# A change to a kernel

A Trainium2 kernel in Tile for eight cores. Each change is traced through the code before it is run; then its result is given, and at the end why.

## The inputs

From the reference program:

~~~python
kernel_name = 'mk_vit_tower_postln_d1_tok_img1024_r4_4dbc27'
~~~

The reference program's inputs, by name, type and shape, before any split over the cores:

~~~text
x: bfloat16 [8, 3, 256, 256]
L0_tok_scharr: bfloat16 [2, 1, 3, 3]
L0_attn_Wq: bfloat16 [256, 256]
L0_attn_bq: bfloat16 [256]
L0_attn_Wk: bfloat16 [256, 256]
L0_attn_bk: bfloat16 [256]
L0_attn_Wv: bfloat16 [256, 256]
L0_attn_bv: bfloat16 [256]
L0_ffn_Wr: bfloat16 [256, 8]
L0_ffn_W1: bfloat16 [8, 256, 1024]
L0_ffn_W2: bfloat16 [8, 1024, 256]
~~~

## The kernel

This version passes the check below.

~~~python
from concourse import mybir
import concourse.bass as bass
ALU = mybir.AluOpType
ACT = mybir.ActivationFunctionType
AX = mybir.AxisListType
ET = mybir.EngineType
F32, F16, BF16 = mybir.dt.float32, mybir.dt.float16, mybir.dt.bfloat16
U32 = mybir.dt.uint32
GROUP = [list(range(8))]
CORES = ("core_a", "core_b", "hbm")
ST = 107
NS = 3 * ST
CAP = 320
EPS = 1e-5
NEG = -1.0e30
def _gray_scale():
    import numpy as np
    w = np.array([0.2989, 0.587, 0.114])
    best = None
    for m in range(1024, 2048):
        beta = w[1] / m
        q = w / beta
        sh = np.array([2.0 ** max(0, int(np.floor(np.log2(2047 / v)))) for v in q])
        n = np.round(q * sh) / sh
        err = np.max(np.abs(n * beta / w - 1))
        if best is None or err < best[0]:
            best = (err, n, beta)
    return best[1], best[2]
GN, GB = _gray_scale()
def input_shard_spec():
    return {
        "x": (CORES, None, None, None),
        "L0_ffn_W1": (CORES, None, None),
        "L0_ffn_W2": (CORES, None, None),
    }
def kernel(tc, ins, outs):
    with tc.sbuf_pool(name="sb", bufs=1) as sb, tc.psum_pool(name="ps", bufs=1) as ps, \
            tc.manual_schedule(engines={ET.PE, ET.DVE, ET.Activation, ET.Pool}):
        _body(tc, tc.nc, ins, outs[0], sb, ps)
def _body(tc, nc, ins, out, sb, ps):
    x = ins["x"]
    v, s, g, pe = nc.vector, nc.scalar, nc.gpsimd, nc.tensor
    def T(name, shape, dt=F32):
        return sb.tile(shape, dt, name=name, tag=name)
    def bank(i, shape, name, dt=F32):
        return ps.tile(shape, dt, name=name, tag=f"bank{i}")
    xt = [T(f"xt{n}", [128, 3, 256], BF16) for n in range(2)]
    xv = x[0].rearrange("c (n p) w -> n p c w", p=128)
    ksc = T("ksc", [128, 18], BF16)
    nc.scalar.dma_start(out=xt[0][:], in_=xv[0])
    nc.sync.dma_start(out=ksc[:], in_=ins["L0_tok_scharr"].rearrange("a b c d -> (b a c d)").unsqueeze(0).broadcast_to((128, 18)))
    nc.sync.dma_start(out=xt[1][:], in_=xv[1])
    W = {}
    for k in ("Wq", "Wk", "Wv"):
        W[k] = T(k, [128, 2, 256], BF16)
    wr = T("wr", [128, 2, 8], BF16)
    bqc = T("bqc", [128, 2], BF16)
    bvc = T("bvc", [128, 2], BF16)
    nc.sync.dma_start(out=wr[:], in_=ins["L0_ffn_Wr"].rearrange("(k p) e -> p k e", p=128))
    for k in ("Wk", "Wq", "Wv"):
        nc.sync.dma_start(out=W[k][:], in_=ins["L0_attn_" + k].rearrange("(k p) d -> p k d", p=128))
    nc.sync.dma_start(out=bqc[:], in_=ins["L0_attn_bq"].rearrange("(k p) -> p k", p=128))
    nc.sync.dma_start(out=bvc[:], in_=ins["L0_attn_bv"].rearrange("(k p) -> p k", p=128))
    w1 = T("w1", [128, 2, 1024], BF16)
    nc.sync.dma_start(out=w1[:], in_=ins["L0_ffn_W1"][0].rearrange("(k p) f -> p k f", p=128))
    w2 = T("w2", [128, 8, 256], BF16)
    nc.sync.dma_start(out=w2[:], in_=ins["L0_ffn_W2"][0].rearrange("(k p) d -> p k d", p=128))
    ohs = T("ohs", [128, 2, 8], BF16)
    oha = T("oha", [128, 8, 2, 8], BF16)
    tb = [T(f"tb{i}", [128, 256], BF16) for i in range(2)]
    rows = [T(f"rows{i}", [128, 8, 256], BF16) for i in range(2)]
    eo = [T(f"eo{t}", [128, 256], BF16) for t in range(3)]
    ea = [T(f"ea{t}", [128, 8, 256], BF16) for t in range(3)]
    ob = [T(f"ob{i}", [128, 256], BF16) for i in range(2)]
    oa = [T(f"oa{i}", [128, 8, 256], BF16) for i in range(2)]
    with tc.collective(replica_groups=GROUP, sems=8,
                       shared_outs=[oha[:]] + [b[:] for b in rows + ea + oa]) as cc:
        sems = list(cc.sems)
        def bcast(dst, src, pat):
            sem = sems.pop(0)
            inc = cc.remote_dma_broadcast_einops(dst[:], src[:], remote_sem=sem, repeat=pat)
            cc.wait_inc(sem, inc, acquire=[dst[:]])
        zz = T("zz", [128, 512], BF16)
        v.memset(zz[:], 0.0)
        dact = T("dact", [128, 1])
        s.activation(dact[:], zz[:, 0:1], ACT.Exp)
        dif = T("dif", [128, 130], F16)
        g.iota(dif[:], [[-1, 130]], base=2, channel_multiplier=1, allow_small_or_imprecise_dtypes=True)
        idif = T("idif", [128, 128], F16)
        g.iota(idif[:], [[-1, 128]], base=0, channel_multiplier=1, allow_small_or_imprecise_dtypes=True)
        G = [T(f"G{n}", [128, 258], F16) for n in range(2)]
        for n in range(2):
            g.memset(G[n][:, 0:1], 0.0)
            g.memset(G[n][:, 257:258], 0.0)
        dgr = T("dgr", [128, 3, 128], F16)
        for c in range(3):
            v.tensor_scalar(dgr[:, c, :], idif[:], 0.0, float(GN[c]), ALU.is_equal, ALU.mult)
        dm = T("dm", [128, 3, 130], F16)
        for dy in range(3):
            v.tensor_scalar(dm[:, dy, :], dif[:], float(dy), None, ALU.is_equal)
        ones = T("ones", [128, 128], BF16)
        v.memset(ones[:], 1.0)
        idb = T("idb", [128, 128], BF16)
        v.tensor_scalar(idb[:], idif[:], 0.0, None, ALU.is_equal)
        negm = T("negm", [128, 128], BF16)
        v.tensor_scalar(negm[:], idif[:], 0.0, NEG, ALU.is_lt, ALU.mult)
        id16 = T("id16", [128, 128], F16)
        v.tensor_scalar(id16[:], idif[:], 0.0, None, ALU.is_equal)
        ext = T("ext", [128, 2, 264], F16)
        v.memset(ext[:], -1.0 / 256)
        for k in range(2):
            v.tensor_scalar(ext[:, k, k * 128:(k + 1) * 128], id16[:], -1.0 / 256, None, ALU.add)
        iota8 = T("iota8", [128, 8], U32)
        g.iota(iota8[:], [[1, 8]], base=0, channel_multiplier=0)
        ustr = T("ustr", [128, 128], BF16)
        v.tensor_scalar(ustr[:], idif[:], 0.0, None, ALU.is_lt)
        iotas = T("iotas", [128, NS], F16)
        g.iota(iotas[:], [[1, NS]], base=-1000, channel_multiplier=0, allow_small_or_imprecise_dtypes=True)
        cst = T("cst", [128, 8, 3])
        g.iota(cst[:], [[384, 8], [ST, 3]], base=-1536, channel_multiplier=1, allow_small_or_imprecise_dtypes=True)
        nhalf = T("nhalf", [128, 1])
        g.memset(nhalf[:], -0.5)
        for t in range(3):
            g.memset(eo[t][96:128, :], 0.0)
        pid = v.partition_id()
        dum = bank(5, [128, 512], "dum")
        for _ in range(7):
            pe.matmul(dum[:], lhsT=zz[:, 0:128], rhs=zz[:], start=True, stop=True)
        gp = bank(0, [128, 2, 256], "gp")
        for n in range(2):
            for c in range(3):
                pe.matmul(gp[:, n, :], lhsT=dgr[:, c, :], rhs=xt[n][:, c, :], start=(c == 0), stop=(c == 2))
        kf = T("kf", [128, 18])
        v.tensor_copy(kf[:], ksc[:])
        B = [T(f"B{dx}", [128, 2, 130], F16) for dx in range(3)]
        def tap(dx, o, dy):
            return kf[:, o * 9 + dy * 3 + dx: o * 9 + dy * 3 + dx + 1]
        for dx in range(3):
            for o in range(2):
                s.activation(B[dx][:, o, :], dm[:, 0, :], ACT.Copy, scale=tap(dx, o, 0))
            if dx < 2:
                s.activation(G[dx][:, 1:257], gp[:, dx, :], ACT.Copy, scale=0.5 * float(GB))
        for dx in range(3):
            for o in range(2):
                for dy in (1, 2):
                    v.scalar_tensor_tensor(B[dx][:, o, :], dm[:, dy, :], tap(dx, o, dy), B[dx][:, o, :], ALU.mult, ALU.add)
        cps = bank(6, [128, 16], "cps")
        for k in range(2):
            pe.matmul(cps[:, 0:8], lhsT=ones[:], rhs=wr[:, k, :], start=(k == 0), stop=(k == 1))
        hT = T("hT", [128, 2, 256], F16)
        cv = [bank(1 + h, [128, 2, 2, 128], f"cv{h}") for h in range(2)]
        def conv(h):
            for d in range(2):
                for dx in range(3):
                    pe.matmul(cv[h][:, d, :, :], lhsT=G[h][:, d * 128 + dx: d * 128 + dx + 128],
                              rhs=B[dx][:, :, 1:129], start=(dx == 0), stop=False)
                for dx in range(3):
                    c, u = (127, 0) if h == 0 else (0, 129)
                    pe.matmul(cv[h][:, d, :, c:c + 1], lhsT=G[1 - h][:, d * 128 + dx: d * 128 + dx + 128],
                              rhs=B[dx][:, :, u:u + 1], start=False, stop=(dx == 2))
                with nc.allow_low_precision(reason="sum of two magnitudes, rounded once to fp16"):
                    v.tensor_reduce(hT[:, d, h * 128:(h + 1) * 128], cv[h][:, d, :, :].rearrange("p o s -> p s o"),
                                    AX.X, ALU.add, apply_absolute_value=True)
        conv(0)
        mps = bank(3, [128, 2, 256], "mps")
        for a in range(2):
            for k in range(2):
                pe.matmul(mps[:, a, :], lhsT=W["Wq"][:, k, a * 128:(a + 1) * 128], rhs=W["Wk"][:, k, :], start=(k == 0), stop=(k == 1))
        for a in range(2):
            for k in range(2):
                pe.matmul(cps[:, 8 + a:9 + a], lhsT=W["Wk"][:, k, a * 128:(a + 1) * 128], rhs=bqc[:, k:k + 1], start=(k == 0), stop=(k == 1))
        M = T("M", [128, 2, 256], F16)
        s.activation(M[:], mps[:], ACT.Copy, scale=1.0 / 16)
        cq = T("cq", [128, 2])
        s.activation(cq[:], cps[:, 8:10], ACT.Copy, scale=1.0 / 16)
        for k in range(2):
            v.scalar_tensor_tensor(ext[:, k, 256:264], cps[:, 0:8], -1.0 / 256, wr[:, k, :], ALU.mult, ALU.add)
        conv(1)
        wvt = T("wvt", [128, 2, 264], F16)
        for a in range(2):
            wp = bank(4 + 3 * a, [128, 264], f"wp{a}")
            for k in range(2):
                pe.matmul(wp[:], lhsT=W["Wv"][:, k, a * 128:(a + 1) * 128], rhs=ext[:, k, :], start=(k == 0), stop=(k == 1))
            s.copy(wvt[:, a, :], wp[:])
        bvr = T("bvr", [128, 2, 128], BF16)
        for k in range(2):
            g.tensor_copy(bvr[:, k, :], bvc[:, k:k + 1].broadcast_to((128, 128)))
        bvps = bank(6, [128, 264], "bvps")
        for k in range(2):
            pe.matmul(bvps[:], lhsT=bvr[:, k, :], rhs=ext[:, k, :], start=(k == 0), stop=(k == 1))
        bve = T("bve", [128, 264])
        gps = [bank(0, [128, 2, 128], "gps0"), bank(5, [128, 2, 128], "gps1")]
        GT = [T(f"GT{i}", [128, 2, 128], F16) for i in range(2)]
        V = [T(f"V{i}", [128, 264], F16) for i in range(2)]
        vps = [bank(3, [128, 264], "vps0"), bank(4, [128, 264], "vps1")]
        sp = [bank(1, [128, 128], "sp0"), bank(2, [128, 256], "sp1")]
        z = [bank(7, [128, 264], "z0"), bank(1, [128, 264], "z1")]
        pt = [bank(6, [128, 1, 128], "pt0"), bank(0, [128, 2, 128], "pt1")]
        nm = [T(f"nm{i}", [128, 1]) for i in range(2)]
        P = [T(f"P{i}", [128, 128 * (i + 1)], F16) for i in range(2)]
        rs = [T(f"rs{i}", [128, 1]) for i in range(2)]
        ri = [T(f"ri{i}", [128, 1]) for i in range(2)]
        dg = [T(f"dg{i}", [128, 128], F16) for i in range(2)]
        PT = [T(f"PT{i}", [128, i + 1, 128], F16) for i in range(2)]
        sl = [slice(0, 128), slice(128, 256)]
        def a_gt(i):
            for a in range(2):
                for k in range(2):
                    pe.matmul(gps[i][:, a, :], lhsT=M[:, k, sl[a]], rhs=hT[:, k, sl[i]], start=(k == 0), stop=(k == 1))
            s.activation(GT[i][:, 0, :], gps[i][:, 0, :], ACT.Identity, bias=cq[:, 0:1])
            v.tensor_scalar(GT[i][:, 1, :], gps[i][:, 1, :], cq[:, 1:2], None, ALU.add)
        def a_v(i):
            for k in range(2):
                pe.matmul(vps[i][:], lhsT=hT[:, k, sl[i]], rhs=wvt[:, k, :], start=(k == 0), stop=(k == 1))
            v.tensor_tensor(V[i][:], vps[i][:], bve[:], ALU.add)
        def a_s(i):
            pe.matmul(sp[i][:, sl[i]], lhsT=idb[:], rhs=negm[:], start=True, stop=False) if i == 0 else None
            for k in range(2):
                pe.matmul(sp[i][:], lhsT=GT[i][:, k, :], rhs=hT[:, k, :128 * (i + 1)], start=(i == 1 and k == 0), stop=(i == 0 and k == 1))
            if i == 1:
                pe.matmul(sp[i][:, sl[i]], lhsT=idb[:], rhs=negm[:], start=False, stop=True)
            v.tensor_reduce(nm[i][:], sp[i][:], AX.X, ALU.max, negate=True)
            s.activation(P[i][:], sp[i][:], ACT.Exp, bias=nm[i][:], accum_out=rs[i][:])
        def a_n(i):
            v.reciprocal(ri[i][:], rs[i][:])
            v.tensor_scalar(dg[i][:], id16[:], ri[i][:], None, ALU.mult)
        def a_r(i):
            for k in range(2):
                pe.matmul(z[i][:], lhsT=hT[:, k, sl[i]], rhs=ext[:, k, :], start=(k == 0), stop=False)
        def a_pv(i):
            for k in range(i + 1):
                pe.matmul(pt[i][:, k, :], lhsT=P[i][:, sl[k]], rhs=dg[i][:], start=True, stop=True)
            s.copy(PT[i][:], pt[i][:])
            for k in range(i + 1):
                pe.matmul(z[i][:], lhsT=PT[i][:, k, :], rhs=V[k][:], start=False, stop=(k == i))
        mx = [T(f"mx{i}", [128, 8]) for i in range(2)]
        ix = [T(f"ix{i}", [128, 8], U32) for i in range(2)]
        def a_route(i):
            v.max(mx[i][:], z[i][:, 256:264])
            v.max_index(ix[i][:], mx[i][:], z[i][:, 256:264])
            v.tensor_tensor(ohs[:, i, :], iota8[:], ix[i][:, 0:1].broadcast_to((128, 8)), ALU.is_equal)
        a_gt(0)
        a_s(0)
        s.copy(bve[:], bvps[:])
        a_v(0)
        a_gt(1)
        a_n(0)
        a_s(1)
        a_r(0)
        a_pv(0)
        a_v(1)
        a_n(1)
        a_r(1)
        a_route(0)
        s.copy(tb[0][:], z[0][:, 0:256])
        bcast(rows[0], tb[0], "R p f -> S p R f")
        a_pv(1)
        a_route(1)
        bcast(oha, ohs, "R p n f -> S p R n f")
        s.copy(tb[1][:], z[1][:, 0:256])
        bcast(rows[1], tb[1], "R p f -> S p R f")
        pp = bank(5, [128, 16, 8], "pp")
        ohf = oha[:].rearrange("p r n e -> p (r n) e")
        pe.matmul(pp[:], lhsT=ustr[:], rhs=ohf, start=True, stop=False)
        for j in range(15):
            pe.matmul(pp[:, j + 1:, :], lhsT=ones[:], rhs=ohf[:, j:j + 1, :].broadcast_to((128, 15 - j, 8)), start=False, stop=(j == 14))
        zc = [T(f"zc{i}", [128, 256]) for i in range(2)]
        mv = [T(f"mv{i}", [128, 2]) for i in range(2)]
        ve = [T(f"ve{i}", [128, 1]) for i in range(2)]
        rstd = [T(f"rstd{i}", [128, 1]) for i in range(2)]
        nb = [T(f"nb{i}", [128, 1]) for i in range(2)]
        lr = [T(f"lr{i}", [128, 8]) for i in range(2)]
        for i in range(2):
            s.copy(zc[i][:], z[i][:, 0:256])
            s.copy(lr[i][:], z[i][:, 256:264])
        for i in range(2):
            st = T(f"st{i}", [128, 6])
            v.bn_stats(st[:], zc[i][:])
            v.bn_aggr(mv[i][:], st[:])
            v.tensor_scalar(ve[i][:], mv[i][:, 1:2], EPS, None, ALU.add)
        sv = T("sv", [128, 16, 1])
        v.scalar_tensor_tensor(sv[:], ohf[:, :, bass.ds(pid, 1)], -1000.0, pp[:, :, bass.ds(pid, 1)], ALU.mult, ALU.add)
        einT = T("einT", [128, 2, NS], BF16)
        ep = [bank(3 + d, [128, NS], f"ep{d}") for d in range(2)]
        order = [2 * r for r in range(8)] + [2 * r + 1 for r in range(8)]
        for m, j in enumerate(order):
            sel = T(f"sel{j}", [128, NS], F16)
            v.tensor_scalar(sel[:], iotas[:], sv[:, j, :], None, ALU.is_equal)
            for d in range(2):
                pe.matmul(ep[d][:], lhsT=rows[j % 2][:, j // 2, sl[d]], rhs=sel[:], start=(m == 0), stop=(m == 15))
        v.tensor_copy(einT[:, 0, :], ep[0][:])
        s.copy(einT[:, 1, :], ep[1][:])
        pm = T("pm", [128, 2, 8])
        v.tensor_tensor(pm[:], pp[:, bass.ds(pid * 2, 2), :], ohs[:], ALU.mult)
        po = T("po", [128, 2])
        v.tensor_reduce(po[:], pm[:], AX.X, ALU.add)
        idxf = T("idxf", [128, 2])
        for i in range(2):
            v.tensor_copy(idxf[:, i:i + 1], ix[i][:, 0:1])
        drop = T("drop", [128, 2])
        v.tensor_scalar(drop[:], po[:], float(CAP), None, ALU.is_ge)
        code = T("code", [128, 2])
        v.scalar_tensor_tensor(code[:], drop[:], 1000.0, po[:], ALU.mult, ALU.add)
        v.tensor_scalar(code[:], code[:], 383.0, -1536.0, ALU.min, ALU.add)
        v.scalar_tensor_tensor(code[:], idxf[:], 384.0, code[:], ALU.mult, ALU.add)
        fac = T("fac", [128, 2])
        v.tensor_scalar(fac[:], drop[:], 1.0, None, ALU.add)
        dcode = T("dcode", [128, 2, 128], F16)
        for i in range(2):
            v.tensor_scalar(dcode[:, i, :], id16[:], code[:, i:i + 1], None, ALU.mult)
        crow = bank(5, [128, 2, 128], "crow")
        cr = T("cr", [128, 256], F16)
        for t in range(3):
            hf = T(f"hf{t}", [128, 8, ST], BF16)
            ts = slice(t * ST, (t + 1) * ST)
            for q in range(2):
                hp = bank((0, 2, 6)[(2 * t + q) % 3], [128, 4, ST], f"hp{t}{q}")
                for f4 in range(4):
                    f = 4 * q + f4
                    for d in range(2):
                        pe.matmul(hp[:, f4, :], lhsT=w1[:, d, f * 128:(f + 1) * 128], rhs=einT[:, d, ts], start=(d == 0), stop=(d == 1))
                if q == 0:
                    s.activation(hf[:, 0:4, :], hp[:], ACT.Relu)
                else:
                    v.tensor_scalar(hf[:, 4:8, :], hp[:], 0.0, None, ALU.max)
            if t == 0:
                for i in range(2):
                    pe.matmul(crow[:, i, :], lhsT=ones[:], rhs=dcode[:, i, :], start=True, stop=True)
                s.copy(cr[:], crow[:])
            op = bank((7, 1, 7)[t], [128, 256], f"op{t}")
            for f in range(8):
                pe.matmul(op[:ST, :], lhsT=hf[:, f, :], rhs=w2[:, f, :], start=(f == 0), stop=(f == 7))
            s.copy(eo[t][:ST, :], op[:ST, :])
            bcast(ea[t], eo[t], "R p f -> S p R f")
            if t == 0:
                for i in range(2):
                    g.tensor_tensor(rstd[i][:], ve[i][:], nhalf[:], ALU.pow)
                    v.tensor_scalar(nb[i][:], mx[i][:, 0:1], rstd[i][:], -1.0, ALU.mult, ALU.mult)
            selt = {}
        for t in range(3):
            for e in range(8):
                q = T(f"st_{e}_{t}", [128, 256], F16)
                v.tensor_scalar(q[:], cr[:], cst[:, e, t:t + 1], None, ALU.is_equal)
                selt[e, t] = q
        pmax = [T(f"pmax{i}", [128, 1]) for i in range(2)]
        tf = [T(f"tf{i}", [128, 256]) for i in range(2)]
        ve2 = [T(f"ve2{i}", [128, 1]) for i in range(2)]
        for i in range(2):
            ex = T(f"ex{i}", [128, 8])
            es = T(f"es{i}", [128, 1])
            s.activation(ex[:], lr[i][:], ACT.Exp, bias=nb[i][:], scale=rstd[i][:], accum_out=es[:])
            s.activation(tf[i][:], zc[i][:], ACT.Copy, scale=fac[:, i:i + 1])
            v.reciprocal(pmax[i][:], es[:])
            v.tensor_scalar(ve2[i][:], ve[i][:], EPS, None, ALU.mult)
        yp = [bank(3 + i, [128, 256], f"yp{i}") for i in range(2)]
        for t in range(3):
            for i in range(2):
                for e in range(8):
                    pe.matmul(yp[i][:], lhsT=selt[e, t][:ST, sl[i]], rhs=ea[t][:ST, e, :],
                              start=(t == 0 and e == 0), stop=(t == 2 and e == 7))
        ov = out.rearrange("b (n p) f -> n p b f", p=128)
        z2 = [T(f"z2{i}", [128, 256]) for i in range(2)]
        zv = [T(f"zv{i}", [128, 2]) for i in range(2)]
        zs = [T(f"zs{i}", [128, 6]) for i in range(2)]
        zr = [T(f"zr{i}", [128, 1]) for i in range(2)]
        for i in range(2):
            v.scalar_tensor_tensor(z2[i][:], yp[i][:], pmax[i][:], tf[i][:], ALU.mult, ALU.add)
            v.bn_stats(zs[i][:], z2[i][:])
            v.bn_aggr(zv[i][:], zs[i][:])
            v.tensor_scalar(zr[i][:], zv[i][:, 1:2], ve2[i][:], None, ALU.add)
            g.tensor_tensor(zr[i][:], zr[i][:], nhalf[:], ALU.pow)
            v.tensor_scalar(ob[i][:], z2[i][:], zv[i][:, 0:1], zr[i][:], ALU.subtract, ALU.mult)
            bcast(oa[i], ob[i], "R p f -> S p R f")
        for i in range(2):
            (nc.sync, nc.scalar)[i].dma_start(out=ov[i], in_=oa[i][:])
~~~

## The check

Each version is built for the chip and then run in the instruction-level simulator with its race detector on. The run must end, and the outputs must be finite and agree with the reference within bounds. A version can fail by a data race, a semaphore race, a deadlock, NaN or inf, wrong values, a read of memory that it has not written, or a refusal by the build. The simulator fills memory that was never written with NaN and refuses most reads of bytes that still belong to an earlier tile. Tile gives a tile its slot at its first write; tiles of one tag take their slots in the order in which the code first writes them, while other ready work may be reordered; a deadlock over slots is found when the kernel is built.

## Change 1, to the kernel above

~~~diff
--- before.py
+++ after.py
@@ -47,8 +47,8 @@
     xt = [T(f"xt{n}", [128, 3, 256], BF16) for n in range(2)]
     xv = x[0].rearrange("c (n p) w -> n p c w", p=128)
     ksc = T("ksc", [128, 18], BF16)
-    nc.scalar.dma_start(out=xt[0][:], in_=xv[0])
-    nc.sync.dma_start(out=ksc[:], in_=ins["L0_tok_scharr"].rearrange("a b c d -> (b a c d)").unsqueeze(0).broadcast_to((128, 18)))
+    nc.sync.dma_start(out=xt[0][:], in_=xv[0])
+    nc.scalar.dma_start(out=ksc[:], in_=ins["L0_tok_scharr"].rearrange("a b c d -> (b a c d)").unsqueeze(0).broadcast_to((128, 18)))
     nc.sync.dma_start(out=xt[1][:], in_=xv[1])
     W = {}
     for k in ("Wq", "Wk", "Wv"):
@@ -81,9 +81,16 @@
             inc = cc.remote_dma_broadcast_einops(dst[:], src[:], remote_sem=sem, repeat=pat)
             cc.wait_inc(sem, inc, acquire=[dst[:]])
         zz = T("zz", [128, 512], BF16)
-        v.memset(zz[:], 0.0)
+        g.memset(zz[:], 0.0)
         dact = T("dact", [128, 1])
-        s.activation(dact[:], zz[:, 0:1], ACT.Exp)
+        v.memset(dact[:], 0.0)
+        s.activation(dact[:], dact[:], ACT.Exp)
+        wn = [0]
+        def warm(n, b, cols=512):
+            wn[0] += 1
+            dum = bank(b, [128, 512], f"dum{wn[0]}")
+            for _ in range(n):
+                pe.matmul(dum[:, :cols], lhsT=zz[:, 0:128], rhs=zz[:, :cols], start=True, stop=True)
         dif = T("dif", [128, 130], F16)
         g.iota(dif[:], [[-1, 130]], base=2, channel_multiplier=1, allow_small_or_imprecise_dtypes=True)
         idif = T("idif", [128, 128], F16)
@@ -92,28 +99,56 @@
         for n in range(2):
             g.memset(G[n][:, 0:1], 0.0)
             g.memset(G[n][:, 257:258], 0.0)
+        dm = T("dm", [128, 3, 130], F16)
         dgr = T("dgr", [128, 3, 128], F16)
+        for dy in range(3):
+            v.tensor_scalar(dm[:, dy, :], dif[:], float(dy), None, ALU.is_equal)
         for c in range(3):
             v.tensor_scalar(dgr[:, c, :], idif[:], 0.0, float(GN[c]), ALU.is_equal, ALU.mult)
-        dm = T("dm", [128, 3, 130], F16)
-        for dy in range(3):
-            v.tensor_scalar(dm[:, dy, :], dif[:], float(dy), None, ALU.is_equal)
+        kf = T("kf", [128, 18])
+        v.tensor_copy(kf[:], ksc[:])
+        warm(5, 5)
+        gp = [bank(0, [128, 256], "gp0"), bank(7, [128, 256], "gp1")]
+        for n in range(2):
+            for c in range(3):
+                pe.matmul(gp[n][:], lhsT=dgr[:, c, :], rhs=xt[n][:, c, :], start=(c == 0), stop=(c == 2))
+            if n == 0:
+                warm(1, 5)
+        B = [T(f"B{dx}", [128, 2, 130], F16) for dx in range(3)]
+        BP = [[T(f"BP{dx}{k}", [128, 2, 130], F16) for k in range(2)] for dx in range(3)]
+        def tap(dx, o, dy):
+            return kf[:, o * 9 + dy * 3 + dx: o * 9 + dy * 3 + dx + 1]
+        for dx in range(3):
+            for o in range(2):
+                s.activation(BP[dx][0][:, o, :], dm[:, 0, :], ACT.Copy, scale=tap(dx, o, 0))
+            if dx < 2:
+                s.activation(G[dx][:, 1:257], gp[dx][:], ACT.Copy, scale=0.5 * float(GB))
+            for o in range(2):
+                g.tensor_scalar(BP[dx][1][:, o, :], dm[:, 2, :], tap(dx, o, 2), None, ALU.mult)
+            for o in range(2):
+                v.tensor_scalar(B[dx][:, o, :], dm[:, 1, :], tap(dx, o, 1), None, ALU.mult)
+        for dx in range(3):
+            for k in range(2):
+                v.tensor_tensor(B[dx][:], B[dx][:], BP[dx][k][:], ALU.add)
         ones = T("ones", [128, 128], BF16)
-        v.memset(ones[:], 1.0)
+        g.memset(ones[:], 1.0)
+        id16 = T("id16", [128, 128], F16)
+        v.tensor_scalar(id16[:], idif[:], 0.0, None, ALU.is_equal)
+        ext = T("ext", [128, 2, 264], F16)
+        g.memset(ext[:], -1.0 / 256)
+        for k in range(2):
+            v.tensor_scalar(ext[:, k, k * 128:(k + 1) * 128], id16[:], -1.0 / 256, None, ALU.add)
         idb = T("idb", [128, 128], BF16)
         v.tensor_scalar(idb[:], idif[:], 0.0, None, ALU.is_equal)
         negm = T("negm", [128, 128], BF16)
         v.tensor_scalar(negm[:], idif[:], 0.0, NEG, ALU.is_lt, ALU.mult)
-        id16 = T("id16", [128, 128], F16)
-        v.tensor_scalar(id16[:], idif[:], 0.0, None, ALU.is_equal)
-        ext = T("ext", [128, 2, 264], F16)
-        v.memset(ext[:], -1.0 / 256)
+        ustr = T("ustr", [128, 128], BF16)
+        v.tensor_scalar(ustr[:], idif[:], 0.0, None, ALU.is_lt)
+        bvr = T("bvr", [128, 2, 128], BF16)
         for k in range(2):
-            v.tensor_scalar(ext[:, k, k * 128:(k + 1) * 128], id16[:], -1.0 / 256, None, ALU.add)
+            g.tensor_copy(bvr[:, k, :], bvc[:, k:k + 1].broadcast_to((128, 128)))
         iota8 = T("iota8", [128, 8], U32)
         g.iota(iota8[:], [[1, 8]], base=0, channel_multiplier=0)
-        ustr = T("ustr", [128, 128], BF16)
-        v.tensor_scalar(ustr[:], idif[:], 0.0, None, ALU.is_lt)
         iotas = T("iotas", [128, NS], F16)
         g.iota(iotas[:], [[1, NS]], base=-1000, channel_multiplier=0, allow_small_or_imprecise_dtypes=True)
         cst = T("cst", [128, 8, 3])
@@ -122,31 +157,18 @@
         g.memset(nhalf[:], -0.5)
         for t in range(3):
             g.memset(eo[t][96:128, :], 0.0)
-        pid = v.partition_id()
-        dum = bank(5, [128, 512], "dum")
-        for _ in range(7):
-            pe.matmul(dum[:], lhsT=zz[:, 0:128], rhs=zz[:], start=True, stop=True)
-        gp = bank(0, [128, 2, 256], "gp")
-        for n in range(2):
-            for c in range(3):
-                pe.matmul(gp[:, n, :], lhsT=dgr[:, c, :], rhs=xt[n][:, c, :], start=(c == 0), stop=(c == 2))
-        kf = T("kf", [128, 18])
-        v.tensor_copy(kf[:], ksc[:])
-        B = [T(f"B{dx}", [128, 2, 130], F16) for dx in range(3)]
-        def tap(dx, o, dy):
-            return kf[:, o * 9 + dy * 3 + dx: o * 9 + dy * 3 + dx + 1]
-        for dx in range(3):
-            for o in range(2):
-                s.activation(B[dx][:, o, :], dm[:, 0, :], ACT.Copy, scale=tap(dx, o, 0))
-            if dx < 2:
-                s.activation(G[dx][:, 1:257], gp[:, dx, :], ACT.Copy, scale=0.5 * float(GB))
-        for dx in range(3):
-            for o in range(2):
-                for dy in (1, 2):
-                    v.scalar_tensor_tensor(B[dx][:, o, :], dm[:, dy, :], tap(dx, o, dy), B[dx][:, o, :], ALU.mult, ALU.add)
         cps = bank(6, [128, 16], "cps")
         for k in range(2):
             pe.matmul(cps[:, 0:8], lhsT=ones[:], rhs=wr[:, k, :], start=(k == 0), stop=(k == 1))
+        mps = bank(3, [128, 2, 256], "mps")
+        for a in range(2):
+            for k in range(2):
+                pe.matmul(mps[:, a, :], lhsT=W["Wq"][:, k, a * 128:(a + 1) * 128], rhs=W["Wk"][:, k, :], start=(k == 0), stop=(k == 1))
+        for a in range(2):
+            for k in range(2):
+                pe.matmul(cps[:, 8 + a:9 + a], lhsT=W["Wk"][:, k, a * 128:(a + 1) * 128], rhs=bqc[:, k:k + 1], start=(k == 0), stop=(k == 1))
+        M = T("M", [128, 2, 256], F16)
+        cq = T("cq", [128, 2])
         hT = T("hT", [128, 2, 256], F16)
         cv = [bank(1 + h, [128, 2, 2, 128], f"cv{h}") for h in range(2)]
         def conv(h):
@@ -162,33 +184,22 @@
                     v.tensor_reduce(hT[:, d, h * 128:(h + 1) * 128], cv[h][:, d, :, :].rearrange("p o s -> p s o"),
                                     AX.X, ALU.add, apply_absolute_value=True)
         conv(0)
-        mps = bank(3, [128, 2, 256], "mps")
-        for a in range(2):
-            for k in range(2):
-                pe.matmul(mps[:, a, :], lhsT=W["Wq"][:, k, a * 128:(a + 1) * 128], rhs=W["Wk"][:, k, :], start=(k == 0), stop=(k == 1))
-        for a in range(2):
-            for k in range(2):
-                pe.matmul(cps[:, 8 + a:9 + a], lhsT=W["Wk"][:, k, a * 128:(a + 1) * 128], rhs=bqc[:, k:k + 1], start=(k == 0), stop=(k == 1))
-        M = T("M", [128, 2, 256], F16)
         s.activation(M[:], mps[:], ACT.Copy, scale=1.0 / 16)
-        cq = T("cq", [128, 2])
         s.activation(cq[:], cps[:, 8:10], ACT.Copy, scale=1.0 / 16)
         for k in range(2):
             v.scalar_tensor_tensor(ext[:, k, 256:264], cps[:, 0:8], -1.0 / 256, wr[:, k, :], ALU.mult, ALU.add)
-        conv(1)
         wvt = T("wvt", [128, 2, 264], F16)
-        for a in range(2):
-            wp = bank(4 + 3 * a, [128, 264], f"wp{a}")
-            for k in range(2):
-                pe.matmul(wp[:], lhsT=W["Wv"][:, k, a * 128:(a + 1) * 128], rhs=ext[:, k, :], start=(k == 0), stop=(k == 1))
-            s.copy(wvt[:, a, :], wp[:])
-        bvr = T("bvr", [128, 2, 128], BF16)
-        for k in range(2):
-            g.tensor_copy(bvr[:, k, :], bvc[:, k:k + 1].broadcast_to((128, 128)))
+        bve = T("bve", [128, 264])
+        wps = [bank(4, [128, 264], "wp0"), bank(7, [128, 264], "wp1")]
         bvps = bank(6, [128, 264], "bvps")
-        for k in range(2):
-            pe.matmul(bvps[:], lhsT=bvr[:, k, :], rhs=ext[:, k, :], start=(k == 0), stop=(k == 1))
-        bve = T("bve", [128, 264])
+        def a_w():
+            for a in range(2):
+                for k in range(2):
+                    pe.matmul(wps[a][:], lhsT=W["Wv"][:, k, a * 128:(a + 1) * 128], rhs=ext[:, k, :], start=(k == 0), stop=(k == 1))
+                s.copy(wvt[:, a, :], wps[a][:])
+            for k in range(2):
+                pe.matmul(bvps[:], lhsT=bvr[:, k, :], rhs=ext[:, k, :], start=(k == 0), stop=(k == 1))
+            s.copy(bve[:], bvps[:])
         gps = [bank(0, [128, 2, 128], "gps0"), bank(5, [128, 2, 128], "gps1")]
         GT = [T(f"GT{i}", [128, 2, 128], F16) for i in range(2)]
         V = [T(f"V{i}", [128, 264], F16) for i in range(2)]
@@ -240,12 +251,13 @@
             v.max_index(ix[i][:], mx[i][:], z[i][:, 256:264])
             v.tensor_tensor(ohs[:, i, :], iota8[:], ix[i][:, 0:1].broadcast_to((128, 8)), ALU.is_equal)
         a_gt(0)
+        conv(1)
         a_s(0)
-        s.copy(bve[:], bvps[:])
-        a_v(0)
         a_gt(1)
+        a_w()
         a_n(0)
         a_s(1)
+        a_v(0)
         a_r(0)
         a_pv(0)
         a_v(1)
@@ -257,27 +269,15 @@
         a_pv(1)
         a_route(1)
         bcast(oha, ohs, "R p n f -> S p R n f")
+        pid = v.partition_id()
         s.copy(tb[1][:], z[1][:, 0:256])
         bcast(rows[1], tb[1], "R p f -> S p R f")
+        warm(4, 2)
         pp = bank(5, [128, 16, 8], "pp")
         ohf = oha[:].rearrange("p r n e -> p (r n) e")
         pe.matmul(pp[:], lhsT=ustr[:], rhs=ohf, start=True, stop=False)
         for j in range(15):
             pe.matmul(pp[:, j + 1:, :], lhsT=ones[:], rhs=ohf[:, j:j + 1, :].broadcast_to((128, 15 - j, 8)), start=False, stop=(j == 14))
-        zc = [T(f"zc{i}", [128, 256]) for i in range(2)]
-        mv = [T(f"mv{i}", [128, 2]) for i in range(2)]
-        ve = [T(f"ve{i}", [128, 1]) for i in range(2)]
-        rstd = [T(f"rstd{i}", [128, 1]) for i in range(2)]
-        nb = [T(f"nb{i}", [128, 1]) for i in range(2)]
-        lr = [T(f"lr{i}", [128, 8]) for i in range(2)]
-        for i in range(2):
-            s.copy(zc[i][:], z[i][:, 0:256])
-            s.copy(lr[i][:], z[i][:, 256:264])
-        for i in range(2):
-            st = T(f"st{i}", [128, 6])
-            v.bn_stats(st[:], zc[i][:])
-            v.bn_aggr(mv[i][:], st[:])
-            v.tensor_scalar(ve[i][:], mv[i][:, 1:2], EPS, None, ALU.add)
         sv = T("sv", [128, 16, 1])
         v.scalar_tensor_tensor(sv[:], ohf[:, :, bass.ds(pid, 1)], -1000.0, pp[:, :, bass.ds(pid, 1)], ALU.mult, ALU.add)
         einT = T("einT", [128, 2, NS], BF16)
@@ -290,6 +290,20 @@
                 pe.matmul(ep[d][:], lhsT=rows[j % 2][:, j // 2, sl[d]], rhs=sel[:], start=(m == 0), stop=(m == 15))
         v.tensor_copy(einT[:, 0, :], ep[0][:])
         s.copy(einT[:, 1, :], ep[1][:])
+        zc = [T(f"zc{i}", [128, 256]) for i in range(2)]
+        mv = [T(f"mv{i}", [128, 2]) for i in range(2)]
+        ve = [T(f"ve{i}", [128, 1]) for i in range(2)]
+        rstd = [T(f"rstd{i}", [128, 1]) for i in range(2)]
+        nb = [T(f"nb{i}", [128, 1]) for i in range(2)]
+        lr = [T(f"lr{i}", [128, 8]) for i in range(2)]
+        for i in range(2):
+            s.copy(zc[i][:], z[i][:, 0:256])
+            s.copy(lr[i][:], z[i][:, 256:264])
+        for i in range(2):
+            st = T(f"st{i}", [128, 6])
+            v.bn_stats(st[:], zc[i][:])
+            v.bn_aggr(mv[i][:], st[:])
+            v.tensor_scalar(ve[i][:], mv[i][:, 1:2], EPS, None, ALU.add)
         pm = T("pm", [128, 2, 8])
         v.tensor_tensor(pm[:], pp[:, bass.ds(pid * 2, 2), :], ohs[:], ALU.mult)
         po = T("po", [128, 2])
~~~

### Trace

1. The diff, hunk by hunk.
 - DMAs: xt[0] moves to the sync queue and ksc to the scalar queue.
 - zz is set by Pool; dact gets its own memset and an in-place Exp; `warm(n, b, cols)` writes dum tiles under a bank tag.
 - dm now precedes dgr; kf moves up. gp splits into gp0 (bank 0) and gp1 (bank 7); `warm(5, 5)` and `warm(1, 5)` use bank 5.
 - B is built from six new tiles BP[dx][k] (F16, [128,2,130]) on ACT and Pool, a DVE product and DVE adds.
 - ones and ext are set by Pool; id16, idb, negm, ustr and bvr are reordered.
 - cps and mps matmuls move before conv(0); conv(1) moves after a_gt(0); wp0, wp1, bvps and the bve copy go into `a_w()`, called after a_gt(1); a_v(0) follows a_s(1).
 - pid is read later; `warm(4, 2)` uses bank 2; the zc/lr/bn block moves after the einT copies.

2. DMA queues. `nc.scalar.dma_start(out=ksc[:]...)` is issued before any ACT compute. The reader is `v.tensor_copy(kf[:], ksc[:])`. xt[n] is read by the gp matmuls. Each is a tile dependency on a DMA completion, so no order between the two queues is relied on. Shapes are unchanged.

3. First writers of the early tiles. `g.memset(zz[:], 0.0)` covers all 512 columns, before warm reads `zz[:, 0:128]` and `zz[:, :cols]` with cols=512. `v.memset(dact[:], 0.0)` precedes the in-place Exp, giving 1. dif and idif come from Pool iotas written before dm and dgr. kf is copied before the first tap. zz is the only memset operand whose engine changed here, and Pool writing SBUF is legal.

4. Does the new B equal the old one? Old: B = dm0·tap0 + dm1·tap1 + dm2·tap2, accumulated in F16. New trip dx=0: ACT writes BP[0][0][:, o, :] = dm0·tap(0,o,0) for o=0,1; Pool writes BP[0][1][:, o, :] = dm2·tap(0,o,2); DVE writes B[0][:, o, :] = dm1·tap(0,o,1). Then k=0,1 adds both. Middle trip dx=1 does the same and G[1]; dx=2 skips G. All 2×130 columns of B and BP are written for each dx before the adds. dm planes are equal-to-0, 1 and 2 tests of one number, so at most one term is nonzero at a place: adding zeros rounds nothing. The indices dy 0, 1, 2 each occur once. Values match.

5. Are the operands legal? `g.tensor_scalar(BP[dx][1][:, o, :], dm[:, 2, :], tap(dx, o, 2), None, ALU.mult)` has SBUF input, SBUF output and a [128,1] fp32 scalar. The Trainium skill (GPSIMD Engine Reference) bars Pool from PSUM only; no PSUM operand appears. Its warning about consecutive Pool instructions concerns partitions written by another core: the moved bvr copy and the products here read and write the same partition, and their inputs come from DVE or DMA. The DVE adds have two SBUF inputs, both starting at partition 0, so the different-quadrant hang is not met. F16 add outputs are plain elementwise, not a reduction.

6. G and gp. gp[0] is [128,256] F32, 1 KiB; gp[1] likewise. For n=0, c=0,1,2 start and stop the group; warm(1,5) writes bank 5; n=1 writes bank 7. `G[dx][:, 1:257]` reads gp[0] at dx=0 and gp[1] at dx=1. Edge columns 0 and 257 still come from the Pool memsets before. Covered for conv's slices d*128+dx .. +128, whose maximum is 258.

7. Question: does a one-buffer bank tag deadlock under manual order? A cycle needs a new tile's first write to be coded before the last access of the old one. Bank by bank:
 - bank 0: gp0 (last read, the G[0] copy), gps0 in a_gt(0), pt1 in a_pv(1), then hp00. Ordered.
 - bank 1: cv0 (reduced in conv(0)), sp0 in a_s(0), z1 in a_r(1), op1. z1's last reads are the moved zc/lr copies, before the expert loop.
 - bank 2: cv1 in conv(1), sp1 in a_s(1), dum3 in warm(4,2), hp01. sp1's reduce and Exp precede dum3.
 - bank 3: mps, read by the M activation; vps0 in a_v(0); ep0.
 - bank 4: wp0, read in a_w; vps1 in a_v(1); ep1.
 - bank 5: dum1, dum2, gps1, pp, crow. pp's last read is pm, before crow.
 - bank 6: cps, last read by cq and the ext stt, before a_w; bvps, read by `s.copy(bve[:], bvps[:])` inside a_w; pt0 in a_pv(0).
 - bank 7: gp1, wp1, z0, op0. wp1 is copied to wvt in a_w, before a_r(0); z0's last reads are zc and lr, before op0.
 Every old tile's last access precedes the next first write. The dum tiles have no reader, so their release depends only on the matmuls.

8. Does any instruction need a value coded later? PE order is: cps/mps, conv(0), a_gt(0), conv(1), a_s(0), a_gt(1), a_w, a_s(1), a_v(0), a_r(0), a_pv(0).
 - a_gt(0) needs M and cq, activated after conv(0), and hT columns 0:128 from conv(0). Present.
 - a_s(0) needs GT[0], idb, negm, hT 0:128. Present.
 - a_gt(1) needs hT 128:256, from conv(1) just before a_s(0). Present.
 - a_w needs Wv, ext's all 264 columns (Pool memset, DVE diagonals, `ext[:, k, 256:264]` stt) and bvr. Present.
 - a_n(0) needs rs[0], from the Exp in a_s(0).
 - a_v(0) needs wvt and bve, both written in a_w. This is the read most exposed by the move, and a_w stands three calls earlier.
 - a_pv(0) needs dg[0], P[0], V[0]. Present.
 So all cross-engine waits point backwards in the code, and in-order queues cannot close a cycle.

9. PSUM accumulation bits. The Trainium skill (PSUM) says a first matmul clears bits over the bank. In cps, columns 0:8 finish both k before column 8 starts, and 8 finishes before 9; finished sums keep their data. mps finishes a=0 before a=1. The z groups sit alone in banks 7 and 1 between a_r and a_pv. warm(1,5) between gp groups is in another bank. No open group is cleared.

10. Overwrites of ext. Pool sets all of ext, DVE overwrites k*128 columns, then 256:264. Pool and DVE write one tile, so Tile must order the two; its tracked write-after-write dependency does. The scaled row in ext uses cps[:, 0:8] with one PSUM input, and wr in SBUF. Legal.

11. pid. `pid = v.partition_id()` comes after the oha broadcast and before its first uses in sv and pm. Both are DVE instructions, so the register's engine matches.

12. The zc block. zc, lr, mv, ve are now written after einT. First readers: ve and nb work at t==0, zc and lr at ex/tf. All later. rstd and nb tiles exist before t==0 writes them. mx is unaffected.

13. Collective: eight bcast calls remain (rows0, oha, rows1, three ea, two oa) against sems=8. None is changed. Sources tb, ohs are written before sending as earlier.

14. Space: BP adds 6×520 = 3120 bytes of data per partition, before padding; the largest groups (rows, ea, oa, 28 KiB; sel and st tiles about 22 KiB) leave the total far below 208 KiB. PSUM keeps eight bank tags, and the largest tile is 2 KiB.

15. Weighing. No fault is found. The riskiest change is delaying the wp1/bvps evacuation into a_w while z0 and pt0 reuse banks 7 and 6; it closes on `s.copy(wvt[:, a, :], wps[a][:])` and `s.copy(bve[:], bvps[:])`, coded before a_r(0) and a_pv(0). Remaining doubt is a builder rule about the Pool tensor_scalar. The forecast is a pass.

Verdict before the run: it passes the check (chance of passing: 90 in 100).

### Result

The version passed the check.

## Why change 1 passed

A near version deadlocked:

~~~text
concourse.bass_interp.DeadlockException: Deadlock detected!
Tile gps1_287 (needed by I-341, InstMatmult from kernel.py::218) is waiting for a slot of tag 'bank5' of pool 'ps' (bufs=1); all of that tag's slots are held by dum_148.
If the tiles on a line above must be live at the same time, raise bufs= for their tag or give some of them another tag.
Core 0, ins I-342, InstMatmult from kernel.py::218 deadlocked waiting for instruction I-341, InstMatmult from kernel.py::218 to start in instruction I-342
Core 0, ins I-343, InstMatmult from kernel.py::218 deadlocked waiting for instruction I-342, InstMatmult from kernel.py::218 to start in instruction I-343
[cut]
~~~

From that version to this one:

~~~diff
--- before.py
+++ after.py
@@ -86,6 +86,8 @@
         v.memset(dact[:], 0.0)
         s.activation(dact[:], dact[:], ACT.Exp)
-        dum = bank(5, [128, 512], "dum")
-        def warm(n, cols=512):
+        wn = [0]
+        def warm(n, b, cols=512):
+            wn[0] += 1
+            dum = bank(b, [128, 512], f"dum{wn[0]}")
             for _ in range(n):
                 pe.matmul(dum[:, :cols], lhsT=zz[:, 0:128], rhs=zz[:, :cols], start=True, stop=True)
@@ -106,5 +108,5 @@
         kf = T("kf", [128, 18])
         v.tensor_copy(kf[:], ksc[:])
-        warm(5)
+        warm(5, 5)
         gp = [bank(0, [128, 256], "gp0"), bank(7, [128, 256], "gp1")]
         for n in range(2):
@@ -112,5 +114,5 @@
                 pe.matmul(gp[n][:], lhsT=dgr[:, c, :], rhs=xt[n][:, c, :], start=(c == 0), stop=(c == 2))
             if n == 0:
-                warm(1)
+                warm(1, 5)
         B = [T(f"B{dx}", [128, 2, 130], F16) for dx in range(3)]
         BP = [[T(f"BP{dx}{k}", [128, 2, 130], F16) for k in range(2)] for dx in range(3)]
@@ -271,5 +273,5 @@
         s.copy(tb[1][:], z[1][:, 0:256])
         bcast(rows[1], tb[1], "R p f -> S p R f")
-        warm(4)
+        warm(4, 2)
         pp = bank(5, [128, 16, 8], "pp")
         ohf = oha[:].rearrange("p r n e -> p (r n) e")
~~~

The place most likely to break is bank 5, which has one slot and serves `dum1`, `dum2`, `gps1`, `pp` and `crow` in turn. What keeps it right is that `warm` creates its own tile on each call: `dum = bank(b, [128, 512], f"dum{wn[0]}")`. `dum1` and `dum2` then have their last write before `gps1` is first written in `a_gt(1)`, and the third burst goes to bank 2 through `warm(4, 2)`, where `sp1` has already been read by the `nm[1]` reduce and the Exp in `a_s(1)`, and `hp01` is first written later.

In the near version one `dum` tile in bank 5 served all three bursts, the last being `warm(4)` after the `rows[1]` broadcast. Its slot could not be released before that burst, but `gps1` needs the slot earlier in the PE order. The message names the two tiles: `gps1_287` waits for `bank5`, whose slots are "held by dum_148". The PE matmuls behind it queue up, the late `warm(4)` among them, so the release never comes.

The deciding rule, a tile holds its slot until its last access, fits the message and the code; the message itself prints only which tile holds the slot. Bank 5 in the old kernel was safe because its single `dum` was used only in one early loop.

The trace in hindsight. The forecast was right. Step 7 decided it: it walks each bank tag, takes `dum1`, `dum2` and `dum3` as separate tiles, and places every last access before the next first write. Recounted, its bank lists hold as far as they go; bank 2 runs `cv1`, `sp1`, `dum3`, `hp01`, then `hp20` by the unchanged index formula. Step 8's order of calls and step 13's eight broadcasts also recount correctly, as does step 14's 3120 bytes as data before padding.

Two side remarks are false, and harmless. Step 3 calls `zz` the only memset operand whose engine changed, but `ones` and `ext` also move from DVE to Pool, as step 1 says. Step 12 puts the first reader of `zc` at ex/tf, but `v.bn_stats(st[:], zc[i][:])` in the moved block reads it first. The doubt over the Pool `tensor_scalar` with a pointer scalar is settled for the build and the simulator only; on a chip it is not run. Step 14's total was estimated, not summed.

To carry over. When a helper that writes a scratch PSUM tile gains a later call, check whether it reuses one tile whose slot another tile of the same one-slot tag needs in between.
